# A change to a kernel

A Trainium2 kernel in Tile for eight cores. Each change is traced through the code before it is run; then its result is given, and at the end why.

## The inputs

From the reference program:

~~~python
kernel_name = 'mk_pixart_seq_d2_seqx_r4_369de7'
~~~

The reference program's inputs, by name, type and shape, before any split over the cores:

~~~text
x: bfloat16 [64, 128, 256]
ctx_1024: bfloat16 [64, 128, 256]
cond_1024: bfloat16 [64, 256]
L0_xcond_Wq: bfloat16 [256, 256]
L0_xcond_bq: bfloat16 [256]
L0_xcond_Wkv: bfloat16 [256, 512]
L0_xcond_bkv: bfloat16 [512]
L0_xcond_Wp: bfloat16 [256, 256]
L0_xcond_bp: bfloat16 [256]
L0_xcond_Wss_q: bfloat16 [256, 512]
L0_xcond_bss_q: bfloat16 [512]
L0_xcond_Wss_kv: bfloat16 [256, 512]
L0_xcond_bss_kv: bfloat16 [512]
L1_xcond_adaln_w: bfloat16 [256, 1536]
L1_xcond_adaln_b: bfloat16 [1536]
L1_xcond_qkv_w: bfloat16 [256, 768]
L1_xcond_qkv_b: bfloat16 [768]
L1_xcond_sa_proj_w: bfloat16 [256, 256]
L1_xcond_sa_proj_b: bfloat16 [256]
L1_xcond_q_w: bfloat16 [256, 256]
L1_xcond_q_b: bfloat16 [256]
L1_xcond_kv_w: bfloat16 [256, 512]
L1_xcond_kv_b: bfloat16 [512]
L1_xcond_ca_proj_w: bfloat16 [256, 256]
L1_xcond_ca_proj_b: bfloat16 [256]
L1_xcond_fc1_w: bfloat16 [256, 1024]
L1_xcond_fc1_b: bfloat16 [1024]
L1_xcond_fc2_w: bfloat16 [1024, 256]
L1_xcond_fc2_b: bfloat16 [256]
~~~

## The kernel

This version passes the check below. Parts that the changes do not touch are left out, as marked.

~~~python
import numpy as np
import concourse.bass as bass
import concourse.tile as tile
from concourse import mybir
from concourse.masks import make_identity
from concourse.libnrt import PhysicalAddress, logical_to_physical_core_id
from concourse.replica_groups import get_dma_mask_from_physical
BF = mybir.dt.bfloat16
F32 = mybir.dt.float32
ALU = mybir.AluOpType
AF = mybir.ActivationFunctionType
CORES = ("core_a", "core_b", "hbm")
NB = 8
D = 256
# ... lines 15 to 19 left out
    }
class _Op:
    __slots__ = ("name", "engs", "fn", "deps", "alloc", "psum", "prio", "not_before", "after", "end", "eng")
class _Sched:
    XLAT = {"PE": 200, "ACT": 130, "DVE": 130, "POOL": 130, "SP": 1500}
    def __init__(self, bufs):
        self.ops, self.bufs = [], bufs
    def op(self, name, engs, fn, deps=(), alloc=None, psum=(), prio=0, not_before=0, after=()):
        o = _Op()
        o.name, o.engs, o.fn, o.prio, o.not_before = name, engs, fn, prio, not_before
# ... lines 30 to 36 stand in the diff
    def run(self, emit=True):
        users = {}
# ... lines 39 to 45 stand in the diff
        order = []
        while todo:
            best = []
            for o in todo:
                if any(d.end is None for d in o.deps) or any(d.end is None for d in o.after):
                    continue
                base = o.not_before
                occ = [u for i, a in enumerate(o.alloc) for u in slots[a][(nxt[a] + i) % self.bufs[a]]]
                if any(u.end is None for u in occ):
                    continue
                base = max([base] + [u.end + 130 for u in occ])
                for e, dur in o.engs.items():
                    t = base
                    for d in o.deps:
                        t = max(t, d.end + (self.XLAT[d.eng] if (d.eng != e or e != "PE") else 0))
                    t = max(t, free.get(e, 0))
                    best.append((t, dur, e, o))
            by_eng = {}
            for t, dur, e, o in best:
                by_eng.setdefault(e, []).append((t, dur, o))
            pick = None
            for e, l in by_eng.items():
                t0 = min(x[0] for x in l)
                c = min((x for x in l if x[0] <= t0 + self.WINDOW), key=lambda x: (x[2].prio, x[0]))
                if pick is None or (c[0], c[2].prio) < (pick[0], pick[3].prio):
                    pick = (c[0], c[1], e, c[2])
# ... lines 72 to 79 stand in the diff
                slots[a][nxt[a]] = users.get((id(o), i), [o])
                nxt[a] = (nxt[a] + 1) % self.bufs[a]
            todo.remove(o)
            order.append(o)
        self.makespan = max(o.end for o in order)
        self.busy = {e: sum(o.engs[e] for o in order if o.eng == e) for e in ("PE", "ACT", "DVE", "POOL")}
        if emit:
# ... lines 87 to 135 stand in the diff
            kc = ap.shape[0] // 128
            t = cst.tile([128, kc, ap.shape[1]], BF, name="w_" + name)
            eng.dma_start(out=t[:], in_=ap.rearrange("(c p) n -> p c n", p=128))
            W[name] = t
            arrive(name, ap.shape[0] * ap.shape[1] * 2)
        BR = {}
        def load_brow(name, eng):
            ap = ins[name]
# ... lines 144 to 149 stand in the diff
        ident = cst.tile([128, 128], BF, name="ident")
        epsc = {}
        with tc.manual_schedule(engines={mybir.EngineType.SP, mybir.EngineType.Pool}):
            load_rows("cond_1024", "A", nc.sync)
            load_pair("c", ct, ctx, 0, nc.sync)
            load_rows("L0_xcond_bss_kv", "A", nc.sync)
            load_rows("L0_xcond_bss_q", "A", nc.sync)
            load_w("L0_xcond_Wss_kv", nc.sync)
            load_pair("x", xt, x, 0, nc.sync)
            load_w("L0_xcond_Wss_q", nc.sync)
            load_w("L0_xcond_Wkv", nc.sync)
            load_w("L0_xcond_Wq", nc.sync)
            load_pair("c", ct, ctx, 1, nc.sync)
            load_pair("x", xt, x, 1, nc.sync)
            load_w("L0_xcond_Wp", nc.sync)
# ... lines 165 to 184 stand in the diff
        NVX = 5
        for i in range(NVX):
            v = big.tile([128, 2, 16, 17], BF, name=f"vx{i}")
            nc.vector.memset(v[:, :, :, 16:17], 1.0)
# ... lines 189 to 199 stand in the diff
        x3 = big.tile([128, NB, D], BF, name="x3")
        fin = big.tile([128, NB, D], BF, name="fin")
        xin = [xt, x1, x2, x3]
        R = {}
        def bc(ap, n):
            return ap.unsqueeze(2).broadcast_to([ap.shape[0], ap.shape[1], n]) if len(ap.shape) == 2 else ap.unsqueeze(3).broadcast_to([*ap.shape, n])
# ... lines 206 to 212 stand in the diff
                nc.tensor.transpose(R["psr" + g][:], t[:], ident[0:n, 0:n])
            def ev(e):
                R["cols" + g] = cst.tile([128, n], F32, name="cols" + g)
                nc.vector.tensor_copy(R["cols" + g][:], R["psr" + g][:])
            o = op("rowsT" + g, {"PE": 100}, pe, alloc="mm", prio=-100, not_before=nb)
            return op("rowsE" + g, {"DVE": 100}, ev, psum=[o], prio=-100)
# ... lines 219 to 226 stand in the diff
            nc.scalar.activation(R["th"][:], R["condT"], AF.Exp, scale=-1.0)
        def f_silu2(e):
            th2 = cst.tile([128, 2, NB], F32, name="th2")
            nc.vector.tensor_scalar(th2[:], R["th"][:], 1.0, None, ALU.add)
            th3 = cst.tile([128, 2, NB], F32, name="th3")
            nc.vector.reciprocal(th3[:], th2[:])
            R["sT"] = cst.tile([128, 2, NB], BF, name="sT")
            nc.vector.tensor_tensor(R["sT"][:], th3[:], R["condT"], ALU.mult)
        o_s1 = op("silu1", {"ACT": 150}, f_silu1, [oA], prio=-100)
        o_sT = op("silu2", {"DVE": 550}, f_silu2, [o_s1], prio=-100)
        def modT(key, wname, col0, nch, bias, prio, plus1=None, bfs=None, deps=()):
            def pe(e):
                ps = R["ps" + key] = ps_mm.tile([128, nch, NB], F32, name="ps_mod", tag="mm")
                for m in range(nch):
                    for k in range(2):
                        nc.tensor.matmul(ps[:, m, :], lhsT=W[wname][:, k, col0 + m * 128:col0 + (m + 1) * 128], rhs=R["sT"][:, k, :],
                                         start=(k == 0), stop=(k == 1))
            def ev(e):
                t = R[key] = cst.tile([128, nch, NB], F32, name="mod_" + key)
                nc.vector.tensor_tensor(t[:], R["ps" + key][:], bc(bias(), NB), ALU.add)
            def ev2(e):
                if plus1:
                    o = R[plus1[0]] = cst.tile([128, 2, NB], F32, name=plus1[0])
                    nc.vector.tensor_scalar(o[:], R[key][:, plus1[1]:plus1[1] + 2, :], 1.0, None, ALU.add)
                if bfs:
                    o = R[bfs[0]] = cst.tile([128, 2, NB], BF, name=bfs[0])
                    nc.vector.tensor_copy(o[:], R[key][:, bfs[1]:bfs[1] + 2, :])
# ... lines 254 to 260 stand in the diff
                    for k in range(2):
                        nc.tensor.matmul(ps[:, m, :], lhsT=W[wname][:, k, col0 + m * 128:col0 + (m + 1) * 128], rhs=R[sh][:, k, :],
                                         start=(k == 0), stop=(k == 1))
# ... lines 264 to 306 stand in the diff
                for k in range(2):
# ... lines 308 to 328 stand in the diff
            t = {}
            U[u] = t
            src = xin[s]
            base = u * 100
            prev = U[u - 4]["y"] if s else None
            eps = 1e-5 if s == 0 else 1e-6
            def lnorm(key, srct, dep, nb, pr):
                def f1(e):
                    t["s6" + key] = st.tile([128, 2, 6], F32, name="s6")
                    t["mv" + key] = st.tile([128, 2, 2], F32, name="mv")
                    for i in range(2):
                        nc.vector.bn_stats(t["s6" + key][:, i, :], srct[:, b0 + i, :])
                def f2(e):
                    for i in range(2):
                        nc.vector.bn_aggr(t["mv" + key][:, i, :], t["s6" + key][:, i, :])
                def f3(e):
                    t["lv" + key] = st.tile([128, 2], F32, name="lnv")
                    nc.scalar.activation(t["lv" + key][:], t["mv" + key][:, :, 1], AF.Ln, bias=epsc[eps][:])
                def f4(e):
                    t["rs" + key] = st.tile([128, 2], F32, name="rs")
                    nc.scalar.activation(t["rs" + key][:], t["lv" + key][:], AF.Exp, scale=-0.5)
                def newton(e):
                    I32 = mybir.dt.int32
                    v = st.tile([128, 2], F32, name="nv")
                    nc.vector.tensor_scalar(v[:], t["mv" + key][:, :, 1], eps, None, ALU.add)
                    y = t["rs" + key] = st.tile([128, 2], F32, name="rs")
                    sh = st.tile([128, 2], I32, name="nsh")
                    nc.vector.tensor_scalar(sh[:], v[:].bitcast(I32), 1, None, ALU.logical_shift_right)
                    nc.vector.tensor_scalar(y[:].bitcast(I32), sh[:], -1, 0x5F3759DF, ALU.mult, ALU.add)
                    for _ in range(3):
                        a = st.tile([128, 2], F32, name="na")
                        nc.vector.tensor_tensor(a[:], y[:], y[:], ALU.mult)
                        nc.vector.scalar_tensor_tensor(a[:], a[:], -0.5, v[:], ALU.mult, ALU.mult)
                        nc.vector.scalar_tensor_tensor(y[:], a[:], 1.5, y[:], ALU.add, ALU.mult)
                def f5(i):
# ... lines 364 to 371 stand in the diff
                if u in NEWTON:
                    o = op(f"nw{key}{u}", {"DVE": 2400}, newton, [o], prio=pr)
                else:
                    o = op(f"ln{key}{u}", {"ACT": 190}, f3, [o], prio=pr)
                    o = op(f"ex{key}{u}", {"ACT": 100}, f4, [o], prio=pr)
# ... lines 377 to 411 stand in the diff
                o_x = o_c = evac_mod("xT", "S_sa", o_msa, o_t, base + 2)
                t_kv = "xT"
            elif s == 2:
                o_x = evac_plain("xT", o_t, base + 2)
            else:
                def f(e):
                    t["xT"] = wk.tile([128, 2, 2, 128], BF, name="xT")
                    for c in range(2):
# ... lines 420 to 428 stand in the diff
                w = W[wname]
                ps = ps_mm.tile([128, 2, 2, 128], F32, name="ps_p", tag="mm")
                for c in range(2):
                    for k in range(2):
                        nc.tensor.matmul(ps[:, c].rearrange("p i t -> p (i t)"), lhsT=w[:, k, col0 + c * 128:col0 + (c + 1) * 128],
                                         rhs=aT[:, k].rearrange("p i t -> p (i t)"), start=(k == 0), stop=(k == 1))
                return ps
            def f_k(e):
                t["psK"] = projT(*wk_, t[kvk])
            def f_ke(e):
                t["KT"] = wk.tile([128, 2, 2, 128], BF, name="KT")
                v_or_a(e, t["KT"][:], t["psK"][:])
            def f_ko(e):
                t["KO"] = wk.tile([128, 2, 2, 128], BF, name="KO")
                (nc.gpsimd if e == "POOL" else nc.vector).tensor_scalar(t["KO"][:], t["KT"][:], maskodd, 0.0, ALU.mult, ALU.add)
            def f_q(e):
                t["psQ"] = projT(*wq, t["xT"])
            def f_qe(e):
                t["QT"] = wk.tile([128, 2, 2, 128], BF, name="QT")
                nc.vector.tensor_tensor(t["QT"][:], t["psQ"][:], bc(R[bq][:, :, b0:b0 + 2], 128), ALU.add)
            def f_v(e):
                w, col = W[wv[0]], wv[1]
                ps = t["psV"] = ps_mm.tile([128, 2, D], F32, name="ps_v", tag="mm")
                for i in range(2):
                    for k in range(2):
                        nc.tensor.matmul(ps[:, i, :], lhsT=t[kvk][:, k, i, :], rhs=w[:, k, col:col + 256], start=(k == 0), stop=(k == 1))
            def f_ve(e):
                V = t["V"] = VX[u % NVX]
                v_or_a(e, V[:, :, :, 0:16], t["psV"][:].rearrange("p i (h e) -> p i h e", e=16))
            wnb = max(T[wk_[0]], T[wq[0]])
            o_k = op(f"K{u}", {"PE": 530}, f_k, [o_c], alloc="mm", prio=base + 3, not_before=T[wk_[0]])
            o_ke = op(f"KT{u}", {"ACT": 480, "DVE": 602}, f_ke, psum=[o_k], prio=base + 3)
            o_ko = op(f"KO{u}", KO_ENG, f_ko, [o_ke], prio=base + 3)
            o_q = op(f"Q{u}", {"PE": 530}, f_q, [o_x, {0: o_bq0, 1: o_bq1, 2: o_c2}[s]], alloc="mm", prio=base + 4, not_before=T[wq[0]])
            o_qe = op(f"QT{u}", {"DVE": 602}, f_qe, [{0: o_bq0, 1: o_bq1, 2: o_c2}[s]], psum=[o_q], prio=base + 4)
            o_v = op(f"V{u}", {"PE": 530}, f_v, [o_c, U[u - NVX]["pv"][1] if u >= NVX else None], alloc="mm", prio=base + 20, not_before=T[wv[0]])
            pvx = U[u - NVX]["pv"][1] if u >= NVX else None
            o_ve = op(f"VE{u}", {"ACT": 500, "DVE": 600}, f_ve, [pvx], psum=[o_v], prio=base + 20)
# ... lines 467 to 494 stand in the diff
                    if i == 0:
# ... lines 496 to 541 stand in the diff
                                             rhs=t["xT"][:, k].rearrange("p i t -> p (i t)"), start=(k == 0), stop=(k == 1))
# ... lines 543 to 549 stand in the diff
            for i in range(2):
# ... lines 551 to 581 stand in the diff
        ET = mybir.EngineType
        with tc.manual_schedule(engines={ET.PE, ET.Activation, ET.DVE, ET.Pool}):
            SCH.run()
        print("est", SCH.makespan, SCH.busy)
        NP = 4
        with tc.collective(replica_groups=[list(range(8))], shared_outs=[recv[:]], sems=NP) as cc:
            for arm in tc.SwitchCoreId([mybir.EngineType.Pool, mybir.EngineType.SP], n=128):
                rank = arm.logical % 8
                root = logical_to_physical_core_id(arm.logical - rank, arm.node_id_4)
                pa = PhysicalAddress.from_phys(root, node_id=arm.node_id_4)
                incs = 0
                for r in range(1, 8):
                    src = logical_to_physical_core_id(arm.logical - rank + r, arm.node_id_4)
                    incs += bin(get_dma_mask_from_physical(src, root)).count("1")
                if rank:
                    mask = get_dma_mask_from_physical(arm.pa.phys, root)
                    for p in range(NP):
                        cc.remote_dma(recv[:, rank, 2 * p:2 * p + 2, :], fin[:, 2 * p:2 * p + 2, :], remote_sem=cc.sems[p],
# ... lines 600 to 607 left out
~~~

## The check

Each version is built for the chip and then run in the instruction-level simulator with its race detector on. The run must end, and the outputs must be finite and agree with the reference within bounds. A version can fail by a data race, a semaphore race, a deadlock, NaN or inf, wrong values, a read of memory that it has not written, or a refusal by the build. The simulator fills memory that was never written with NaN and refuses most reads of bytes that still belong to an earlier tile. Tile gives a tile its slot at its first write; tiles of one tag take their slots in the order in which the code first writes them, while other ready work may be reordered; a deadlock over slots is found when the kernel is built. The race detector takes semaphore waits and drains, with what follows from them, as order. Queue order serves between TensorE's matmuls and transposes, except in the row-tile case below; on another engine it does not order a compute instruction's write after an earlier compute instruction's read, whatever the distance. It also counts as data races, when nothing orders them, two engines on one PSUM bank and 32-partition quadrant, reads included; two matmuls from different row tiles of one tiling mode into one bank and quadrant; and two Pool instructions in which different Q7 cores both read or both write the same 16 partitions, the cores being counted from each operand's start partition. A wait on an engine's compute instruction covers its earlier compute instructions. Most reads of SBUF or PSUM bytes last written under another tensor's name are refused, padding included.

## Change 1, to the kernel above

~~~diff
--- before.py
+++ after.py
@@ -30,7 +30,7 @@
         o.alloc = [alloc] if isinstance(alloc, str) else list(alloc or ())
         o.psum = [p if isinstance(p, tuple) else (p, 0) for p in psum]
         o.deps = [d for d in list(deps) + [p for p, _ in o.psum] if d is not None]
-        o.after = list(after)
+        o.after = after
         o.end = None
         self.ops.append(o)
         return o
@@ -39,7 +39,7 @@
         for o in self.ops:
             for p, i in o.psum:
                 users.setdefault((id(p), i), []).append(o)
-        free = {}
+        free = {"POOL": 3600, "ACT": 1400}
         slots = {k: [[] for _ in range(n)] for k, n in self.bufs.items()}
         nxt = {k: 0 for k in self.bufs}
         todo = list(self.ops)
@@ -72,8 +72,7 @@
             assert pick, [(o.name, [d.name for d in o.deps if d.end is None], o.alloc) for o in todo][:12]
             t, dur, e, o = pick
             if len(o.engs) > 1:
-                ch = min(((tt + dd, tt, dd, ee) for tt, dd, ee, oo in best if oo is o))
-                _, t, dur, e = ch
+                _, t, dur, e = min((tt + dd + self.BIAS.get(ee, 0), tt, dd, ee) for tt, dd, ee, oo in best if oo is o)
             o.end, o.eng = t + dur, e
             free[e] = o.end
             for i, a in enumerate(o.alloc):
@@ -87,49 +86,51 @@
             for o in order:
                 o.fn(o.eng)
         return order
-    WINDOW = 150
+    WINDOW = 0
+    BIAS = {"DVE": 300}
 def kernel(tc, ins, outs):
     nc = tc.nc
     out = outs[0]
     x, ctx, cond = ins["x"], ins["ctx_1024"], ins["cond_1024"]
     cst = tc.sbuf_pool(name="cst", bufs=1)
     big = tc.sbuf_pool(name="big", bufs=1)
-    wk = tc.sbuf_pool(name="wk", bufs=5)
-    hp = tc.sbuf_pool(name="hp", bufs=3)
-    pp = tc.sbuf_pool(name="pp", bufs=5)
+    wk = tc.sbuf_pool(name="wk", bufs=4)
+    hp = tc.sbuf_pool(name="hp", bufs=2)
+    pp = tc.sbuf_pool(name="pp", bufs=4)
     st = tc.sbuf_pool(name="st", bufs=8)
-    ps_mm = tc.psum_pool(name="ps_mm", bufs=3)
+    ps_mm = tc.psum_pool(name="ps_mm", bufs=4)
     ps_s = tc.psum_pool(name="ps_s", bufs=2)
-    ps_o = tc.psum_pool(name="ps_o", bufs=1)
-    with cst as cst, big as big, wk as wk, hp as hp, pp as pp, st as st, ps_mm as ps_mm, ps_s as ps_s, ps_o as ps_o:
+    with cst as cst, big as big, wk as wk, hp as hp, pp as pp, st as st, ps_mm as ps_mm, ps_s as ps_s:
         mask_np = ((np.arange(128) // 16) % 2).astype(np.float32).reshape(128, 1)
         table = nc.inline_tensor(mask_np)
-        SCH = _Sched({"mm": 3, "s": 2, "o": 1})
+        SCH = _Sched({"mm": 4, "s": 2})
         op = SCH.op
         xt = big.tile([128, NB, D], BF, name="xt")
         ct = big.tile([128, NB, D], BF, name="ct")
         rowsA = cst.tile([24, 128], BF, name="rowsA")
-        rowsB = cst.tile([38, 128], BF, name="rowsB")
+        rowsB = cst.tile([32, 128], BF, name="rowsB")
+        rowsC = cst.tile([6, 128], BF, name="rowsC")
+        rowt_of = {"A": rowsA, "B": rowsB, "C": rowsC}
         ROW = {}
-        nrow = {"A": 0, "B": 0}
+        nrow = {"A": 0, "B": 0, "C": 0}
         T = {}
-        clock = {"sp": 300, "dma": 0}
+        clock = {"sp": 50, "dma": 0}
         def arrive(key, nbytes, sw=False):
             if sw:
                 T[key] = 0
                 return
             clock["sp"] += 365
             clock["dma"] = max(clock["dma"], clock["sp"] + 650) + nbytes / 330
-            T[key] = clock["dma"] + 1500
+            T[key] = clock["dma"] + 900
         def load_rows(name, g, eng):
-            t = rowsA if g == "A" else rowsB
+            t = rowt_of[g]
             ap = ins[name]
             ap = ap.rearrange("(c p) -> c p", p=128) if len(ap.shape) == 1 else ap.rearrange("b (c p) -> (b c) p", p=128)
             n = ap.shape[0]
             ROW[name] = (g, nrow[g], n)
             eng.dma_start(out=t[nrow[g]:nrow[g] + n, :], in_=ap)
             nrow[g] += n
-            arrive(name, n * 256, eng is nc.gpsimd)
+            arrive("rows_" + name, n * 256, eng is nc.gpsimd)
         W = {}
         def load_w(name, eng):
             ap = ins[name]
@@ -144,6 +145,7 @@
             t = cst.tile([1, ap.shape[0]], BF, name="br_" + name)
             eng.dma_start(out=t[:], in_=ap.rearrange("(o n) -> o n", o=1))
             BR[name] = t
+            arrive("br_" + name, 512, eng is nc.gpsimd)
         def load_pair(key, t, src, p, eng):
             eng.dma_start(out=t[:, 2 * p:2 * p + 2, :], in_=src[2 * p:2 * p + 2].rearrange("b t d -> t b d"))
             arrive((key, p), 131072)
@@ -165,20 +167,23 @@
             for p in (2, 3):
                 load_pair("c", ct, ctx, p, nc.sync)
                 load_pair("x", xt, x, p, nc.sync)
-            for n in ["L1_xcond_adaln_w", "L1_xcond_qkv_w", "L1_xcond_sa_proj_w", "L1_xcond_kv_w", "L1_xcond_q_w", "L1_xcond_ca_proj_w",
-                      "L1_xcond_fc1_w", "L1_xcond_fc2_w"]:
+            for n in ["L1_xcond_adaln_w", "L1_xcond_qkv_w", "L1_xcond_sa_proj_w"]:
+                load_w(n, nc.sync)
+            for n in ["L1_xcond_adaln_b", "L1_xcond_sa_proj_b", "L1_xcond_ca_proj_b", "L1_xcond_fc2_b"]:
+                load_brow(n, nc.sync)
+            for n in ["L1_xcond_adaln_b", "L1_xcond_qkv_b", "L1_xcond_q_b", "L1_xcond_kv_b", "L1_xcond_fc1_b"]:
+                load_rows(n, "B", nc.sync)
+            for n in ["L1_xcond_kv_w", "L1_xcond_q_w", "L1_xcond_ca_proj_w", "L1_xcond_fc1_w", "L1_xcond_fc2_w"]:
                 load_w(n, nc.sync)
             make_identity(nc, ident[:])
+            for n in ["L0_xcond_bq", "L0_xcond_bkv"]:
+                load_rows(n, "C", nc.gpsimd)
             for e in (1e-5, 1e-6):
                 epsc[e] = cst.tile([128, 1], F32, name=f"eps{len(epsc)}")
                 nc.gpsimd.memset(epsc[e][:], e)
-            for n in ["L0_xcond_bq", "L0_xcond_bkv", "L1_xcond_adaln_b", "L1_xcond_qkv_b", "L1_xcond_q_b", "L1_xcond_kv_b", "L1_xcond_fc1_b"]:
-                load_rows(n, "B", nc.gpsimd)
-                if n == "L0_xcond_bkv":
-                    maskodd_t = cst.tile([128, 1], F32, name="maskodd")
-                    nc.gpsimd.dma_start(out=maskodd_t[:], in_=table[:])
-            for n in ["L0_xcond_bp", "L1_xcond_sa_proj_b", "L1_xcond_ca_proj_b", "L1_xcond_fc2_b", "L1_xcond_adaln_b"]:
-                load_brow(n, nc.gpsimd)
+            maskodd_t = cst.tile([128, 1], F32, name="maskodd")
+            nc.gpsimd.dma_start(out=maskodd_t[:], in_=table[:])
+            load_brow("L0_xcond_bp", nc.gpsimd)
         maskodd = maskodd_t[:]
         nc.scalar.preload_act_table_set("natural_log_exp_and_others")
         VX = []
@@ -189,11 +194,6 @@
             VX.append(v)
         ones8 = cst.tile([1, 8], BF, name="ones8")
         nc.vector.memset(ones8[:], 1.0)
-        PR = []
-        for i in range(4):
-            t = cst.tile([128, D], BF, name=f"P{i}")
-            nc.vector.memset(t[:], 0.0)
-            PR.append(t)
         den = big.tile([128, 3, NB, 16], F32, name="den")
         x1 = big.tile([128, NB, D], BF, name="x1")
         x2 = big.tile([128, NB, D], BF, name="x2")
@@ -206,7 +206,7 @@
         def v_or_a(e, out_ap, in_ap):
             (nc.scalar.copy if e == "ACT" else nc.vector.tensor_copy)(out_ap, in_ap)
         def transpose_rows(g, nb):
-            t = rowsA if g == "A" else rowsB
+            t = rowt_of[g]
             n = nrow[g]
             def pe(e):
                 R["psr" + g] = ps_mm.tile([128, n], BF, name="ps_r", tag="mm")
@@ -219,8 +219,9 @@
         def BT(n):
             g, r, k = ROW[n]
             return R["cols" + g][:, r:r + k]
-        oA = transpose_rows("A", T["L0_xcond_bss_q"])
-        oB = transpose_rows("B", 13000)
+        oA = transpose_rows("A", T["rows_L0_xcond_bss_q"])
+        oC = transpose_rows("C", 4500)
+        oB = transpose_rows("B", T["rows_L1_xcond_fc1_b"])
         def f_silu1(e):
             R["condT"] = BT("cond_1024").rearrange("p (b c) -> p c b", c=2)
             R["th"] = cst.tile([128, 2, NB], F32, name="th")
@@ -254,7 +255,7 @@
             o = op("mod" + key, {"PE": 500}, pe, [o_sT, *deps], alloc="mm", prio=prio, not_before=T[wname])
             o = op("modE" + key, {"DVE": 100}, ev, [oA, *deps], psum=[o], prio=prio)
             return op("modF" + key, {"DVE": 150}, ev2, [o], prio=prio)
-        def vecT(key, wname, col0, sh, bias, dt, prio, deps):
+        def vecT(key, wname, col0, sh, bias, dt, prio, deps, rows):
             def pe(e):
                 ps = R["ps" + key] = ps_mm.tile([128, 2, NB], F32, name="ps_mod", tag="mm")
                 for m in range(2):
@@ -264,43 +265,52 @@
             def ev(e):
                 t = R[key] = cst.tile([128, 2, NB], dt, name=key)
                 nc.vector.tensor_tensor(t[:], R["ps" + key][:], bc(bias(), NB), ALU.add)
-            o = op("vec" + key, {"PE": 250}, pe, [oB, *deps], alloc="mm", prio=prio, not_before=T[wname])
+            o = op("vec" + key, {"PE": 250}, pe, [rows, *deps], alloc="mm", prio=prio, not_before=T[wname])
             return op("vecE" + key, {"DVE": 100}, ev, psum=[o], prio=prio)
-        def prow(idx, vkey, wname, brow, prio, deps):
+        dpool = nc.dram_tensor("row_scratch", [6, NB, D], BF)
+        rowt = cst.tile([NB, 6, D], BF, name="rowt")
+        BCT = {}
+        def bias_row(key, idx, vkey, wname, brow, prio, deps, gate=None, nb=0):
             def pe(e):
-                ps = R["psP%d" % idx] = ps_mm.tile([NB, D], F32, name="ps_row", tag="mm")
+                ps = R["psP" + key] = ps_mm.tile([NB, D], F32, name="ps_row", tag="mm")
                 if vkey:
                     for k in range(2):
                         nc.tensor.matmul(ps[:], lhsT=R[vkey][:, k, :], rhs=W[wname][:, k, :], start=(k == 0), stop=False)
                 nc.tensor.matmul(ps[:], lhsT=ones8[:], rhs=BR[brow][:], start=not vkey, stop=True)
             def ev(e):
-                nc.vector.tensor_copy(PR[idx][0:NB, :], R["psP%d" % idx][:])
-            o = op("P%d" % idx, {"PE": 400}, pe, deps, alloc="mm", prio=prio, not_before=max(T[wname], 16000) if wname else 20000)
-            return op("PE%d" % idx, {"DVE": 330}, ev, psum=[o], prio=prio)
+                if gate is None:
+                    nc.vector.tensor_copy(rowt[:, idx, :], R["psP" + key][:])
+                else:
+                    nc.vector.tensor_tensor(rowt[:, idx, :], R["psP" + key][:], rowt[:, gate, :], ALU.mult)
+            o = op("P" + key, {"PE": 400}, pe, deps, alloc="mm", prio=prio, not_before=max(T[wname] if wname else 0, nb))
+            return op("PE" + key, {"DVE": 335}, ev, psum=[o], prio=prio)
+        def spread(name, lo, n, prio, deps):
+            def f(e):
+                nc.sync.dma_start(out=dpool[lo:lo + n].rearrange("g b d -> b g d"), in_=rowt[:, lo:lo + n, :])
+                t = BCT[name] = cst.tile([128, n, NB * D], BF, name="bc_" + name)
+                nc.sync.dma_start(out=t[:], in_=dpool[lo:lo + n].rearrange("g b d -> (g b d)").unsqueeze(0).broadcast_to([128, n * NB * D]).rearrange("p (g n) -> p g n", g=n))
+            return op("spread" + name, {"SP": 3500 + 1600 * n}, f, deps, prio=prio)
         BSS_KV, BSS_Q = "L0_xcond_bss_kv", "L0_xcond_bss_q"
         o_mkv = modT("m_kv", "L0_xcond_Wss_kv", 0, 4, lambda: BT(BSS_KV), -90, ("S_kv", 0), ("shkv", 2))
         o_mq = modT("m_q", "L0_xcond_Wss_q", 0, 4, lambda: BT(BSS_Q), -89, ("S_q", 0), ("shq", 2))
-        o_bq0 = vecT("bq0", "L0_xcond_Wq", 0, "shq", lambda: BT("L0_xcond_bq"), F32, -80, [o_mq])
-        o_v0 = vecT("v0", "L0_xcond_Wkv", 256, "shkv", lambda: BT("L0_xcond_bkv")[:, 2:4], BF, 300, [o_mkv])
-        o_P0 = prow(0, "v0", "L0_xcond_Wp", "L0_xcond_bp", 300, [o_v0])
+        o_bq0 = vecT("bq0", "L0_xcond_Wq", 0, "shq", lambda: BT("L0_xcond_bq"), F32, -80, [o_mq], oC)
+        o_v0 = vecT("v0", "L0_xcond_Wkv", 256, "shkv", lambda: BT("L0_xcond_bkv")[:, 2:4], BF, -50, [o_mkv], oC)
+        o_B0 = bias_row("0", 0, "v0", "L0_xcond_Wp", "L0_xcond_bp", -50, [o_v0], nb=5500)
+        o_bc0 = spread("0", 0, 1, -50, [o_B0])
         AW = "L1_xcond_adaln_w"
         AB = "L1_xcond_adaln_b"
-        PB = 600
+        PB = 150
         o_msa = modT("m_sa", AW, 0, 4, lambda: BT(AB)[:, 0:4], PB, ("S_sa", 2), ("shsa", 0), [oB])
         o_mff = modT("m_ff", AW, 768, 4, lambda: BT(AB)[:, 6:10], PB + 900, ("S_ff", 2), None, [oB])
         QW = "L1_xcond_qkv_w"
-        o_bq1 = vecT("bq1", QW, 0, "shsa", lambda: BT("L1_xcond_qkv_b")[:, 0:2], F32, PB, [o_msa])
-        o_v1 = vecT("v1", QW, 512, "shsa", lambda: BT("L1_xcond_qkv_b")[:, 4:6], BF, PB, [o_msa])
-        o_P1 = prow(1, "v1", "L1_xcond_sa_proj_w", "L1_xcond_sa_proj_b", PB, [o_v1])
+        o_bq1 = vecT("bq1", QW, 0, "shsa", lambda: BT("L1_xcond_qkv_b")[:, 0:2], F32, PB, [o_msa], oB)
+        o_v1 = vecT("v1", QW, 512, "shsa", lambda: BT("L1_xcond_qkv_b")[:, 4:6], BF, PB, [o_msa], oB)
         def f_c2(e):
             bq2 = R["bq2"] = cst.tile([128, 2, NB], F32, name="bq2")
             nc.vector.tensor_copy(bq2[:], bc(BT("L1_xcond_q_b"), NB))
             v2 = R["v2"] = cst.tile([128, 2, NB], BF, name="v2")
             nc.vector.tensor_copy(v2[:], bc(BT("L1_xcond_kv_b")[:, 2:4], NB))
         o_c2 = op("c2", {"DVE": 150}, f_c2, [oB], prio=PB + 100)
-        o_P2 = prow(2, "v2", "L1_xcond_ca_proj_w", "L1_xcond_ca_proj_b", PB + 500, [o_c2])
-        o_P3 = prow(3, None, None, "L1_xcond_fc2_b", PB + 900, [])
-        dpool = nc.dram_tensor("gate_scratch", [2, NB, D], BF)
         def f_gate(e):
             psb = R["psb"] = ps_mm.tile([NB, 2, D], F32, name="ps_row", tag="mm")
             for gi, col in enumerate((512, 1280)):
@@ -308,21 +318,31 @@
                     nc.tensor.matmul(psb[:, gi, :], lhsT=R["sT"][:, k, :], rhs=W[AW][:, k, col:col + 256], start=(k == 0), stop=False)
                 nc.tensor.matmul(psb[:, gi, :], lhsT=ones8[:], rhs=BR[AB][:, col:col + 256], start=False, stop=True)
         def f_gate2(e):
-            R["grow"] = cst.tile([NB, 2, D], BF, name="grow")
-            nc.vector.tensor_copy(R["grow"][:], R["psb"][:])
-        def f_gate3(e):
-            nc.sync.dma_start(out=dpool[:].rearrange("g b d -> b g d"), in_=R["grow"][:])
-            G = R["G"] = cst.tile([128, 2, NB * D], BF, name="G")
-            nc.sync.dma_start(out=G[:], in_=dpool[:].rearrange("g b d -> (g b d)").unsqueeze(0).broadcast_to([128, 2 * NB * D]).rearrange("p (g n) -> p g n", g=2))
-        o_g = op("gate", {"PE": 800}, f_gate, [o_sT], alloc="mm", prio=PB, not_before=T[AW])
-        o_g = op("gate2", {"DVE": 600}, f_gate2, psum=[o_g], prio=PB)
-        o_G = op("gate3", {"SP": 6000}, f_gate3, [o_g], prio=PB)
+            nc.vector.tensor_copy(rowt[:, 1, :], R["psb"][:, 0, :])
+            nc.vector.tensor_copy(rowt[:, 4, :], R["psb"][:, 1, :])
+        o_g = op("gate", {"PE": 800}, f_gate, [o_sT], alloc="mm", prio=PB, not_before=T["br_" + AB])
+        o_g = op("gate2", {"DVE": 670}, f_gate2, psum=[o_g], prio=PB)
+        o_B1 = bias_row("1", 2, "v1", "L1_xcond_sa_proj_w", "L1_xcond_sa_proj_b", PB, [o_v1, o_g], gate=1, nb=T["br_L1_xcond_sa_proj_b"])
+        o_B2 = bias_row("2", 3, "v2", "L1_xcond_ca_proj_w", "L1_xcond_ca_proj_b", PB, [o_c2])
+        o_B3 = bias_row("3", 5, None, None, "L1_xcond_fc2_b", PB, [o_g], gate=4, nb=T["br_L1_xcond_fc2_b"])
+        o_bc1 = spread("1", 1, 2, PB, [o_B1])
+        o_bc2 = spread("2", 3, 3, PB, [o_B2, o_B3])
+        def bcast(s):
+            return BCT[str(min(s, 2))][:, (0, 1, 0, 2)[s], :]
+        def gate(s):
+            return BCT["1"][:, 0] if s == 1 else BCT["2"][:, 1]
         def wsel(s):
             if s == 0:
                 return ("L0_xcond_Wq", 0), ("L0_xcond_Wkv", 0), ("L0_xcond_Wkv", 256), "L0_xcond_Wp", "bq0"
             if s == 1:
                 return (QW, 0), (QW, 256), (QW, 512), "L1_xcond_sa_proj_w", "bq1"
             return ("L1_xcond_q_w", 0), ("L1_xcond_kv_w", 0), ("L1_xcond_kv_w", 256), "L1_xcond_ca_proj_w", "bq2"
+        def resid(u, t, src, s, b0, prev, nb, pr):
+            def f(e):
+                t["xb"] = wk.tile([128, 2, D], BF, name="xb")
+                (nc.gpsimd if e == "POOL" else nc.vector).tensor_tensor(
+                    t["xb"][:].rearrange("p i d -> p (i d)"), src[:, b0:b0 + 2, :].rearrange("p i d -> p (i d)"), bcast(s)[:, b0 * D:(b0 + 2) * D], ALU.add)
+            return op(f"XB{u}", {"POOL": 1060}, f, [prev, (o_bc0, o_bc1, o_bc2, o_bc2)[s]], prio=pr, not_before=nb)
         def unit_ops(u):
             s, p = u // 4, u % 4
             b0 = 2 * p
@@ -364,8 +384,14 @@
                     def f(e):
                         if i == 0:
                             t["xn" + key] = wk.tile([128, 2, D], BF, name="xn_" + key)
-                        eng = nc.gpsimd if e == "POOL" else nc.vector
-                        eng.tensor_scalar(t["xn" + key][:, i, :], srct[:, b0 + i, :], t["mv" + key][:, i, 0:1], t["rs" + key][:, i:i + 1], ALU.subtract, ALU.mult)
+                        mv, rs, xn = t["mv" + key], t["rs" + key], t["xn" + key][:, i, :]
+                        if e == "POOL":
+                            if "nm" + key not in t:
+                                nm = t["nm" + key] = st.tile([128, 2], F32, name="nm")
+                                nc.gpsimd.scalar_tensor_tensor(nm[:], mv[:, :, 0], -1.0, rs[:], ALU.mult, ALU.mult)
+                            nc.gpsimd.tensor_scalar(xn, srct[:, b0 + i, :], rs[:, i:i + 1], t["nm" + key][:, i:i + 1], ALU.mult, ALU.add)
+                        else:
+                            nc.vector.tensor_scalar(xn, srct[:, b0 + i, :], mv[:, i, 0:1], rs[:, i:i + 1], ALU.subtract, ALU.mult)
                     return f
                 o = op(f"st{key}{u}", {"DVE": 670}, f1, [dep], prio=pr, not_before=nb)
                 o = op(f"ag{key}{u}", {"DVE": 150}, f2, [o], prio=pr)
@@ -377,35 +403,38 @@
                     ACT_LN.append(o)
                 o0 = op(f"n0{key}{u}", NORM_ENG, f5(0), [o], prio=pr)
                 return [o0, op(f"n1{key}{u}", NORM_ENG, f5(1), [o, o0], prio=pr)]
-            def transp(key, get, deps, pr):
-                def pe(e):
-                    ps = t["pt" + key] = ps_mm.tile([128, 2, 2, 128], BF, name="ps_t", tag="mm")
-                    sap = get()
-                    for i in range(2):
+            def transp(key, get, deps, pr, side=None):
+                def pe(i):
+                    def f(e):
+                        if i == 0:
+                            t["pt" + key] = ps_mm.tile([128, 2, 2, 128], BF, name="ps_t", tag="mm")
                         for c in range(2):
-                            nc.tensor.transpose(ps[:, c, i, :], sap[:, i, c * 128:(c + 1) * 128], ident[:])
-                return op(f"tr{key}{u}", {"PE": 280}, pe, deps, alloc="mm", prio=pr)
+                            nc.tensor.transpose(t["pt" + key][:, c, i, :], get()[:, i, c * 128:(c + 1) * 128], ident[:])
+                    return f
+                deps = deps if len(deps) == 2 else deps * 2
+                o = op(f"tr{key}{u}.0", {"PE": 140}, pe(0), [deps[0], side], alloc="mm", prio=pr)
+                return o, op(f"tr{key}{u}.1", {"PE": 140}, pe(1), [deps[1], o], prio=pr)
             def evac_mod(key, S, o_S, o_t, pr):
                 def f(e):
                     t[key] = wk.tile([128, 2, 2, 128], BF, name=key)
                     nc.vector.tensor_tensor(t[key][:], t["pt" + key][:], bc(R[S][:, :, b0:b0 + 2], 128), ALU.mult)
-                return op(f"ev{key}{u}", {"DVE": 602}, f, [o_S], psum=[o_t], prio=pr)
+                return op(f"ev{key}{u}", {"DVE": 602}, f, [o_S, o_t[1]], psum=[o_t[0]], prio=pr)
             def evac_plain(key, o_t, pr):
                 def f(e):
                     t[key] = wk.tile([128, 2, 2, 128], BF, name=key)
                     v_or_a(e, t[key][:], t["pt" + key][:])
-                return op(f"ev{key}{u}", {"ACT": 480, "DVE": 340}, f, psum=[o_t], prio=pr)
+                return op(f"ev{key}{u}", {"ACT": 480, "DVE": 340}, f, [o_t[1]], psum=[o_t[0]], prio=pr)
             nbx = T[("x", p)] if s == 0 else 0
             if s == 0:
                 oc = lnorm("c", ct, None, T[("c", p)], base + 0)
-                o_t = transp("cT", lambda: t["xnc"], oc + [o_mkv], base + 1)
+                o_t = transp("cT", lambda: t["xnc"], oc, base + 1, o_mkv)
                 o_c = evac_mod("cT", "S_kv", o_mkv, o_t, base + 2)
             elif s == 2:
                 pv4 = U[u - 4]["pv"][1]
                 o_t = transp("cT", lambda: ct[:, b0:b0 + 2, :], [pv4], base + 1)
                 o_c = evac_plain("cT", o_t, base + 2)
             ox = lnorm("x", src, prev, nbx, base + 0)
-            o_t = transp("xT", lambda: t["xnx"], ox + [(o_mq, o_msa, None, o_mff)[s]], base + 1)
+            o_t = transp("xT", lambda: t["xnx"], ox, base + 1, (o_mq, o_msa, None, o_mff)[s])
             if s == 0:
                 o_x = evac_mod("xT", "S_q", o_mq, o_t, base + 2)
             elif s == 1:
@@ -420,9 +449,10 @@
                         for i in range(2):
                             nc.vector.tensor_scalar(t["xT"][:, c, i, :], t["ptxT"][:, c, i, :], R["S_ff"][:, c, b0 + i:b0 + i + 1],
                                                     R["m_ff"][:, c, b0 + i:b0 + i + 1], ALU.mult, ALU.add)
-                o_x = op(f"evxT{u}", {"DVE": 1000}, f, [o_mff], psum=[o_t], prio=base + 2)
+                o_x = op(f"evxT{u}", {"DVE": 1000}, f, [o_mff, o_t[1]], psum=[o_t[0]], prio=base + 2)
                 ffn_ops(u, t, b0, o_x, base)
                 return
+            o_xb = resid(u, t, src, s, b0, prev, nbx, base + 8)
             kvk = "xT" if s == 1 else "cT"
             wq, wk_, wv, wp, bq = wsel(s)
             def projT(wname, col0, aT):
@@ -467,28 +497,34 @@
             t["pv"] = []
             onrm = []
             for i in range(2):
-                def f_s(e, i=i):
-                    sts = t["s", i] = [ps_s.tile([128, 2, 4, 128], F32, name="s", tag="s") for _ in range(2)]
-                    t["P", i] = pp.tile([128, 4, 4, 128], BF, name="P")
-                    for half in range(2):
+                def f_s(half, i=i):
+                    def f(e):
+                        if ("P", i) not in t:
+                            t["P", i] = pp.tile([128, 4, 4, 128], BF, name="P")
+                        sp = t["s", i, half] = ps_s.tile([128, 2, 4, 128], F32, name="s", tag="s")
                         for j in range(4):
                             c, par = j // 2, j % 2
                             n = 32 if par else 16
                             lhs = t["KO"] if par else t["KT"]
                             for r in (2 * half, 2 * half + 1):
-                                nc.tensor.matmul(sts[half][:, r % 2, j, :], lhsT=lhs[32 * r:32 * r + n, c, i, :], rhs=t["QT"][32 * r:32 * r + n, c, i, :],
+                                nc.tensor.matmul(sp[:, r % 2, j, :], lhsT=lhs[32 * r:32 * r + n, c, i, :], rhs=t["QT"][32 * r:32 * r + n, c, i, :],
                                                  start=True, stop=True, tile_position=(32 * r, 0))
+                    return f
                 def f_e(half, i=i):
                     def f(e):
                         nc.scalar.activation(t["P", i][:, 2 * half:2 * half + 2].rearrange("p r j t -> p (r j t)"),
-                                             t["s", i][half][:].rearrange("p r j t -> p (r j t)"), AF.Exp, scale=0.25)
+                                             t["s", i, half][:].rearrange("p r j t -> p (r j t)"), AF.Exp, scale=0.25)
                     return f
-                def f_pv(e, i=i):
-                    o = t["o", i] = ps_o.tile([128, 16, 17], F32, name="o", tag="o")
-                    for r in range(4):
-                        for j in range(4):
-                            h = (j // 2) * 8 + 2 * r + (j % 2)
-                            nc.tensor.matmul(o[:, h, :], lhsT=t["P", i][:, r, j, :], rhs=t["V"][:, i, h, :], start=True, stop=True)
+                def f_pv(half, i=i):
+                    def f(e):
+                        if half == 0:
+                            t["o", i] = ps_mm.tile([128, 16, 17], F32, name="o", tag="mm")
+                        o = t["o", i]
+                        for r in (2 * half, 2 * half + 1):
+                            for j in range(4):
+                                h = (j // 2) * 8 + 2 * r + (j % 2)
+                                nc.tensor.matmul(o[:, h, :], lhsT=t["P", i][:, r, j, :], rhs=t["V"][:, i, h, :], start=True, stop=True)
+                    return f
                 def f_rec(e, i=i):
                     nc.vector.reciprocal(den[:, s, b0 + i, :], t["o", i][:, :, 16])
                 def f_nrm(e, i=i):
@@ -496,46 +532,46 @@
                         t["O"] = wk.tile([128, 2, D], BF, name="O")
                     nc.vector.tensor_tensor(t["O"][:, i, :].rearrange("p (h e) -> p h e", e=16), t["o", i][:, :, 0:16], bc(den[:, s, b0 + i, :], 16), ALU.mult)
                 pb = base + 10 + 20 * i
-                o_s = op(f"S{u}.{i}", {"PE": 700}, f_s, [o_ke, o_ko, o_qe], alloc=["s", "s"], prio=pb)
-                o_e0 = op(f"E{u}.{i}0", {"ACT": 904}, f_e(0), psum=[(o_s, 0)], prio=pb)
-                o_e1 = op(f"E{u}.{i}1", {"ACT": 904}, f_e(1), [o_e0], psum=[(o_s, 1)], prio=pb)
-                o_pv = op(f"PV{u}.{i}", {"PE": 430}, f_pv, [o_e0, o_e1, o_ve] + onrm[-1:], alloc="o", prio=pb + 2)
+                o_s0 = op(f"S{u}.{i}0", {"PE": 400}, f_s(0), [o_ke, o_ko, o_qe], alloc="s", prio=pb)
+                o_e0 = op(f"E{u}.{i}0", {"ACT": 904}, f_e(0), psum=[o_s0], prio=pb)
+                o_s1 = op(f"S{u}.{i}1", {"PE": 400}, f_s(1), [o_s0], alloc="s", prio=pb + 1)
+                o_e1 = op(f"E{u}.{i}1", {"ACT": 904}, f_e(1), [o_e0], psum=[o_s1], prio=pb + 1)
+                o_pv0 = op(f"PV{u}.{i}0", {"PE": 215}, f_pv(0), [o_e0, o_ve], alloc="mm", prio=pb + 2)
+                o_pv = op(f"PV{u}.{i}1", {"PE": 215}, f_pv(1), [o_e1, o_pv0], prio=pb + 2)
                 t["pv"].append(o_pv)
                 ACT_LN.append(o_e1)
-                o_r = op(f"R{u}.{i}", {"DVE": 165}, f_rec, psum=[o_pv], prio=pb + 2)
-                onrm.append(op(f"N{u}.{i}", {"DVE": 335}, f_nrm, [o_r], psum=[o_pv], prio=pb + 2))
+                o_r = op(f"R{u}.{i}", {"DVE": 165}, f_rec, [o_pv], psum=[o_pv0], prio=pb + 2)
+                onrm.append(op(f"N{u}.{i}", {"DVE": 335}, f_nrm, [o_r], psum=[o_pv0], prio=pb + 2))
             o_t = transp("OT", lambda: t["O"], onrm, base + 35)
             o_ot = evac_plain("OT", o_t, base + 35)
             def f_y(e):
                 ps = t["psY"] = ps_mm.tile([128, 2, D], F32, name="ps_y", tag="mm")
                 for i in range(2):
                     for k in range(2):
-                        nc.tensor.matmul(ps[:, i, :], lhsT=t["OT"][:, k, i, :], rhs=W[wp][:, k, :], start=(k == 0), stop=False)
-                    nc.tensor.matmul(ps[:, i, :], lhsT=ident[:, b0 + i:b0 + i + 1].broadcast_to([128, 128]), rhs=PR[s][:], start=False, stop=True)
+                        nc.tensor.matmul(ps[:, i, :], lhsT=t["OT"][:, k, i, :], rhs=W[wp][:, k, :], start=(k == 0), stop=(k == 1))
             dst = xin[s + 1]
-            o_y = op(f"Y{u}", {"PE": 800}, f_y, [o_ot, (o_P0, o_P1, o_P2)[s]], alloc="mm", prio=base + 36, not_before=T[wp]) if s != 1 else op(f"Y{u}", {"PE": 800}, f_y, [o_ot, o_P1, o_G], alloc="mm", prio=base + 36)
+            o_y = op(f"Y{u}", {"PE": 530}, f_y, [o_ot, o_xb], alloc="mm", prio=base + 36, not_before=T[wp])
             if s == 1:
                 def f_y1(e):
                     t["g"] = wk.tile([128, 2, D], BF, name="tg")
-                    nc.vector.tensor_tensor(t["g"][:].rearrange("p i d -> p (i d)"), t["psY"][:].rearrange("p i d -> p (i d)"), R["G"][:, 0, b0 * D:(b0 + 2) * D], ALU.mult)
+                    nc.vector.tensor_tensor(t["g"][:].rearrange("p i d -> p (i d)"), t["psY"][:].rearrange("p i d -> p (i d)"), gate(1)[:, b0 * D:(b0 + 2) * D], ALU.mult)
                 def f_y2(e):
-                    nc.vector.tensor_tensor(dst[:, b0:b0 + 2, :], t["g"][:], src[:, b0:b0 + 2, :], ALU.add)
-                o_y = op(f"YG{u}", {"DVE": 602}, f_y1, [o_G], psum=[o_y], prio=base + 36)
+                    nc.vector.tensor_tensor(dst[:, b0:b0 + 2, :], t["g"][:], t["xb"][:], ALU.add)
+                o_y = op(f"YG{u}", {"DVE": 602}, f_y1, psum=[o_y], prio=base + 36)
                 t["y"] = op(f"YA{u}", {"DVE": 335}, f_y2, [o_y], prio=base + 36)
             else:
                 def f_ya(e):
-                    nc.vector.tensor_tensor(dst[:, b0:b0 + 2, :], t["psY"][:], src[:, b0:b0 + 2, :], ALU.add)
+                    nc.vector.tensor_tensor(dst[:, b0:b0 + 2, :], t["psY"][:], t["xb"][:], ALU.add)
                 t["y"] = op(f"YA{u}", {"DVE": 602}, f_ya, psum=[o_y], prio=base + 36)
         def ffn_ops(u, t, b0, o_x, base):
             og = []
+            o_xb = resid(u, t, x3, 3, b0, U[u - 4]["y"], 0, base + 8)
             F1, F2 = "L1_xcond_fc1_w", "L1_xcond_fc2_w"
             for m in range(0, 8, 2):
-                tag = "mm" if (m // 2) % 2 else "s"
-                def f1(e, m=m, tag=tag):
+                def f1(e, m=m):
                     if "hT" not in t:
                         t["hT"] = hp.tile([128, 8, 2, 128], BF, name="hT")
-                    pool = ps_mm if tag == "mm" else ps_s
-                    ps = t["h", m] = pool.tile([128, 2, 2, 128], F32, name="ps_h" + tag, tag=tag)
+                    ps = t["h", m] = ps_mm.tile([128, 2, 2, 128], F32, name="ps_h", tag="mm")
                     for q in range(2):
                         for k in range(2):
                             nc.tensor.matmul(ps[:, q].rearrange("p i t -> p (i t)"), lhsT=W[F1][:, k, (m + q) * 128:(m + q + 1) * 128],
@@ -543,7 +579,7 @@
                 def f2(e, m=m):
                     for q in range(2):
                         nc.scalar.activation(t["hT"][:, m + q], t["h", m][:, q], AF.Gelu_apprx_tanh, bias=BT("L1_xcond_fc1_b")[:, m + q:m + q + 1])
-                o = op(f"F{u}.{m}", {"PE": 530}, f1, [o_x], alloc=tag, prio=base + 5 + m, not_before=T[F1], after=ACT_LN)
+                o = op(f"F{u}.{m}", {"PE": 530}, f1, [o_x], alloc="mm", prio=base + 5 + m, not_before=T[F1], after=ACT_LN)
                 og.append(op(f"G{u}.{m}", {"ACT": 716}, f2, [oB] + ACT_LN, psum=[o], prio=base + 5 + m))
             yo = None
             fins = []
@@ -551,31 +587,29 @@
                 for k0 in range(0, 8, 2):
                     def f3(e, i=i, k0=k0):
                         if k0 == 0 and i == 0:
-                            t["psF"] = ps_o.tile([128, 2, D], F32, name="ps_f", tag="o")
+                            t["psF"] = ps_s.tile([128, 2, D], F32, name="ps_f", tag="s")
                         ps = t["psF"]
                         for k in (k0, k0 + 1):
-                            nc.tensor.matmul(ps[:, i, :], lhsT=t["hT"][:, k, i, :], rhs=W[F2][:, k, :], start=(k == 0), stop=False)
-                        if k0 == 6:
-                            nc.tensor.matmul(ps[:, i, :], lhsT=ident[:, b0 + i:b0 + i + 1].broadcast_to([128, 128]), rhs=PR[3][:], start=False, stop=True)
-                    deps = [og[k0 // 2], yo, o_P3]
+                            nc.tensor.matmul(ps[:, i, :], lhsT=t["hT"][:, k, i, :], rhs=W[F2][:, k, :], start=(k == 0), stop=(k == 7))
+                    deps = [og[k0 // 2], yo]
                     if k0 == 0 and i == 0:
-                        yo = yfirst = op(f"H{u}.{i}{k0}", {"PE": 265}, f3, deps, alloc="o", prio=base + 12, not_before=T[F2])
+                        yo = yfirst = op(f"H{u}.{i}{k0}", {"PE": 265}, f3, deps + [o_xb], alloc="s", prio=base + 12, not_before=T[F2])
                     else:
-                        yo = op(f"H{u}.{i}{k0}", {"PE": 265 + 130 * (k0 == 6)}, f3, deps, prio=base + 12 + k0)
+                        yo = op(f"H{u}.{i}{k0}", {"PE": 265}, f3, deps, prio=base + 12 + k0)
                 def f4(e, i=i):
                     t["g", i] = wk.tile([128, D], BF, name="tg1")
-                    nc.vector.tensor_tensor(t["g", i][:], t["psF"][:, i, :], R["G"][:, 1, (b0 + i) * D:(b0 + i + 1) * D], ALU.mult)
+                    nc.vector.tensor_tensor(t["g", i][:], t["psF"][:, i, :], gate(3)[:, (b0 + i) * D:(b0 + i + 1) * D], ALU.mult)
                 def f5(e, i=i):
-                    nc.vector.tensor_tensor(fin[:, b0 + i, :], t["g", i][:], x3[:, b0 + i, :], ALU.add)
+                    nc.vector.tensor_tensor(fin[:, b0 + i, :], t["g", i][:], t["xb"][:, i, :], ALU.add)
                 fins.append((i, f4, f5, yo))
             for i, f4, f5, y in fins:
-                o = op(f"FG{u}.{i}", {"DVE": 335}, f4, [yo, o_G], psum=[yfirst], prio=base + 20)
+                o = op(f"FG{u}.{i}", {"DVE": 335}, f4, [y], psum=[yfirst], prio=base + 20)
                 t["fin"] = op(f"FA{u}.{i}", {"DVE": 200}, f5, [o], prio=base + 20)
         U = {}
         ACT_LN = []
         NEWTON = (15,)
-        NORM_ENG = {"POOL": 527, "DVE": 200}
-        KO_ENG = {"POOL": 660, "DVE": 250}
+        NORM_ENG = {"POOL": 560, "DVE": 256}
+        KO_ENG = {"POOL": 660, "DVE": 263}
         for u in range(16):
             unit_ops(u)
         recv = big.tile([128, 8, NB, D], BF, name="recv")
~~~

### Trace

1. The diff in order.
- `_Sched`: `o.after` becomes an alias; `free` gets starting values; the engine choice gets a `BIAS`; `WINDOW` is 0.
- Pools: `wk` 5→4, `hp` 3→2, `pp` 5→4, `ps_mm` 3→4; `ps_o` is removed.
- Rows: `rowsB` is split into B and C; `T` keys gain prefixes; load order changes.
- `PR` is removed; `rowt`, a six-row DRAM scratch and `BCT` arrive.
- `resid` adds the `xb` tile on Pool. Pool normalisation uses a new `nm`.
- Transposes, S and PV are split into halves; PV moves to tag "mm", `psF` to tag "s".
- Y and H lose the bias matmul; the FFN loses its alternating tag.

2. PSUM space. `ps_s` tiles are [128,2,4,128] F32, 4096 bytes, so 2 slots take 4 banks. The largest "mm" tile is 2048 bytes, so 4 slots take 4 banks. The total is 8, which is exactly what exists. `o` is 16*17*4 = 1088 bytes and `psF` is 2048.

3. Do row tiles meet in a bank? `sp[:, r % 2, j, :]` puts each r in its own 2048-byte bank. For half 0, r=0 goes to bank 0 and r=1 to bank 1; for half 1, r=2 and r=3 do likewise. A slot passes from one half to another, or to `psF`, only after its readers release it, so a semaphore stands between different row tiles. No pair remains.

4. Accumulation bits. The Trainium skill's PSUM page says that `first_mm` clears the whole bank's bits on the written quadrants. In `psF` the `yo` chain finishes i=0 (k=0..7) before i=1 starts, and a finished sum needs no bits. PV uses `start=True, stop=True` per h, so nothing accumulates. Y now stops at `k == 1`, which closes each group.

5. Row indices. B: adaln 12 + qkv 6 + q 2 + kv 4 + fc1 8 = 32. C: bq 2 + bkv 4 = 6. A: 16 + 4 + 4 = 24. All match the tiles. `BT("L0_xcond_bq")` finds group C, and `vecT` takes `rows=oC` for bq0 and v0, `oB` for bq1 and v1. Every key read, such as `T["br_" + AB]` and `T["rows_L1_xcond_fc1_b"]`, is set by a load.

6. `rowt` and `BCT`. Writers: 0 by B0; 1 and 4 by `gate2`; 2 by B1 (gate 1); 3 by B2; 5 by B3 (gate 4). Spread "1" covers 1..2 after B1, which follows `o_g`; spread "2" covers 3..5 after B2 and B3. `bcast` picks local index 0,1,0,2, that is rows 0,2,3,5. `gate(1)` is row 1 and `gate(3)` is local 1 of "2", row 4. All are correct. The DRAM write and read-back touch the same slice of one tensor under Tile's tracking, so the second DMA waits for the first; spreads use disjoint rows.

7. Arithmetic. For s=1: x + g*P1 + g*y equals the old g*(y+P1)+x. s=3 is alike; s=0 and s=2 add the bias without a gate. The Pool norm computes x*rs + (-mean*rs), equal to (x-mean)*rs. The added bf16 roundings are small.

8. Pool legality. `scalar_tensor_tensor(nm[:], mv[:, :, 0], -1.0, rs[:], ...)` has [128,2] SBUF operands, as has `tensor_scalar` with two F32 pointer scalars. `xb` adds two bf16 SBUF tensors. No PSUM is touched, and every operand starts at partition 0, so each Q7 core keeps its own 16 partitions. Whether Pool takes `scalar_tensor_tensor` the Trainium skill does not say, so some doubt stays.

9. Is `nm` always written before use? If n0 goes to DVE and n1 to Pool, the `not in t` test makes it on n1. If both go to Pool, n1 reuses it after `o0`. Written on every path.

10. The alias `o.after = after`. F12.m now also waits for entries appended later, ln13 and ln14. Those depend on units 9 and 10's `y`, never on F12. Unit 15 is in `NEWTON` and appends nothing. No cycle; the Gelu ops merely follow every Exp and Ln in the emitted order.

11. Slots of `wk` at 4. Unit u+4 writes `xnx`, `xb`, `xT` after `U[u]["y"]`, and s=2's early `cT`, KT and KO after `pv[1]` of u-4, when its S reads are already emitted. So each p has at most one live tile per tag, four in all.

12. `hp` at 2. G14.0 needs hT12 released by the last H12. F12.0,2,4,6 fill the four mm slots first through priority ties; F13 follows as G12.x frees them. ACT work per unit is 4*716 = 2864 against H's 8*265 = 2120, so H12 is emitted well before F15 would need G14.0's slot. The order follows from the estimate, not from a dependency.

13. `pp` at 4. P lives from E to `PV{u}.{i}1`. PV0 is ready right after the first E, PV1 right after the second, and S is held to two slots. More than four live P would require V or mm to lag several 904-unit Exps. The printed estimates do not show that.

14. OT and mm. `trOT{u}.0` takes an mm slot after N.0, but its reader waits for N.1, which needs PV{u}.10 to take another. Could three other allocations bring the ring back to that slot first? E{u}.10 ends about 904 after E{u}.01 with ACT busy, so PV10 is ready at about 1034. N.0 ends near 1175 and OT.0 is ready near 1305. PV10 normally allocates before OT.0. S priorities (base+10, +11, +30, +31) keep one unit's halves together. A stall needs several interleavings; nothing printed forces it.

15. SBUF growth: `BCT` adds 4096 + 8192 + 12288, `rowt` 3072 and `xb` 4096, against the freed `G`, `PR`, one buffer per `wk` tag, one P and one hT of 4096 each. The net growth is small.

16. Weighing. Data flow, banks and indices close on printed lines. The remaining risks are schedule ones: the mm ring of step 14 and the reduced `hp` and `pp`, which would appear as a stall at build, and Pool's `scalar_tensor_tensor`. The riskiest new access is the split OT transpose holding an mm slot; the line `o_pv0 = op(..., [o_e0, o_ve], alloc="mm", ...)` lets PV take its slot earlier. The forecast is a pass.

Verdict before the run: it passes the check (chance of passing: 75 in 100).

### Result

The version was refused by the build.

~~~text
ValueError: I-238: Engine Pool is invalid for TensorScalarPtr instruction. Must be DVE. A scalar_tensor_tensor runs only on the Vector engine (DVE), and the compiler refuses the program. Use nc.vector.scalar_tensor_tensor
~~~

## Trying a fix

The build stops on a `scalar_tensor_tensor` given to Pool: it appears as `TensorScalarPtr` and is accepted on DVE only. Step 8 raised this doubt but left it open. The one printed Pool call is the line that fills `nm` in `f5`, added by the change; the two in `newton` are on `nc.vector`. The repair must give the Pool branch the same affine form without this instruction. `tensor_tensor` can form `nm` = mean*rs, and `tensor_scalar` can then compute x*rs - nm by multiply and subtract, so the -1.0 is not needed. Moving the call to `nc.vector` would instead put work on DVE inside an operation that `_Sched` booked on Pool. No other printed `nc.gpsimd` call has this form.

~~~diff
--- before.py
+++ after.py
@@ -389,6 +389,6 @@
                             if "nm" + key not in t:
                                 nm = t["nm" + key] = st.tile([128, 2], F32, name="nm")
-                                nc.gpsimd.scalar_tensor_tensor(nm[:], mv[:, :, 0], -1.0, rs[:], ALU.mult, ALU.mult)
-                            nc.gpsimd.tensor_scalar(xn, srct[:, b0 + i, :], rs[:, i:i + 1], t["nm" + key][:, i:i + 1], ALU.mult, ALU.add)
+                                nc.gpsimd.tensor_tensor(nm[:], mv[:, :, 0], rs[:], ALU.mult)
+                            nc.gpsimd.tensor_scalar(xn, srct[:, b0 + i, :], rs[:, i:i + 1], t["nm" + key][:, i:i + 1], ALU.mult, ALU.subtract)
                         else:
                             nc.vector.tensor_scalar(xn, srct[:, b0 + i, :], mv[:, i, 0:1], rs[:, i:i + 1], ALU.subtract, ALU.mult)
~~~

Both patched calls use instruction forms that Pool already has in this kernel: `tensor_tensor` in `resid`, `tensor_scalar` with a pointer scalar in the old normalisation. The value x*rs - mean*rs equals the intended one. No tile or instruction is added, and all operands start at partition 0. The refusal came while instructions were being emitted, so a stall over the smaller `wk`, `hp` and `pp` pools, or a race, may still be hidden. That keeps the forecast a guarded pass. Chance of passing: 76 in 100.

The patched version passed the check.

The run confirms that the build takes `tensor_tensor` and `tensor_scalar` on Pool for this work, and that no second fault under the check was hidden behind the refusal; the patched version was not run on a chip. The patch cures the fault. It adds no order and gives up only the single instruction that scaled by -1.0; the work stays on Pool, with `nm` still shared by both halves.

## Why change 1 failed

The deciding rule, that a `scalar_tensor_tensor` runs only on the Vector engine, comes from the message. Before the change the Pool branch of the norm issued one `tensor_scalar` with `ALU.subtract, ALU.mult`, which took the mean and the scale directly; no `nm` was needed, and `scalar_tensor_tensor` was printed only on `nc.vector`.

On a chip. The build refuses this version, so no program exists and nothing reaches a chip.

The trace in hindsight. Step 8 went wrong. It checked the call's memory, shapes and partitions under "Pool legality", but left open whether Pool takes the instruction at all. Its [128,2] operands belong to that call alone: the `tensor_scalar` beside it works on [128, 256] rows with two [128, 1] scalars. Step 16 nevertheless forecast a pass, treating an unsettled engine as a small risk.

The printed code gave a warning: in its printed lines the earlier kernel uses `scalar_tensor_tensor` only through `nc.vector`, while its Pool norm and `KO` use `tensor_scalar`.

Step 10 names the appended entries `ln13` and `ln14`; the code appends the `ex` ops that follow them, and the conclusion is the same. Step 11's "at most one live tile per tag" leaves out `tg1`, of which each FFN unit makes two.

Steps 12 to 14 named schedule risks in `hp`, `pp` and the mm ring. The patched version keeps those pool sizes, the split transposes and the early PV allocation, and it passed, so none of them stalled it. Step 12's hT argument still rests on estimated durations, as it says. Steps 2, 4 and 5 hold.

To carry over. When a change moves a calculation to Pool with an instruction that the passing kernel issues only on the Vector engine, settle whether Pool takes that instruction before anything else; `scalar_tensor_tensor` is refused there, while `tensor_scalar` and `tensor_tensor` are accepted in the forms used here.
